# A change to a kernel

A Trainium2 kernel in raw Bass. Each change is traced through the code before it is run; then its result is given, and at the end why.

## The inputs

The reference program's inputs, by name, type and shape:

~~~text
L0_attn_hidden_states: float32 [2, 1024, 256]
L0_attn_Wqkv_w: float32 [4096, 256]
L0_attn_Wqkv_b: float32 [4096]
L0_attn_lambda_q1: float32 [128]
L0_attn_lambda_k1: float32 [128]
L0_attn_lambda_q2: float32 [128]
L0_attn_lambda_k2: float32 [128]
L0_attn_subln_w: float32 [256]
L0_attn_out_w: float32 [256, 2048]
L0_attn_out_b: float32 [256]
L0_ffn_W1: float32 [1024, 256]
L0_ffn_W2: float32 [256, 1024]
L0_ffn_W3: float32 [1024, 256]
L1_attn_Wq: float32 [256, 256]
L1_attn_bq: float32 [256]
L1_attn_Wk: float32 [256, 256]
L1_attn_bk: float32 [256]
L1_attn_Wv: float32 [256, 256]
L1_attn_bv: float32 [256]
L1_attn_Wo: float32 [256, 256]
L1_attn_bo: float32 [256]
L1_ffn_w12: float32 [8, 256, 256]
L1_ffn_w3: float32 [8, 256, 128]
L1_ffn_router_w: float32 [8, 256]
L1_ffn_expert_bias: float32 [8]
L1_ffn_sw1: float32 [1024, 256]
L1_ffn_sw2: float32 [1024, 256]
L1_ffn_sw3: float32 [256, 1024]
~~~

## The kernel

This version passes the check below. Parts that the changes do not touch are left out, as marked.

~~~python
from contextlib import ExitStack
import itertools
import numpy as np
import concourse.bass as bass
from concourse import mybir
F32 = mybir.dt.float32
F32R = mybir.dt.float32r
BF16 = mybir.dt.bfloat16
I32 = mybir.dt.int32
U32 = mybir.dt.uint32
ACT = mybir.ActivationFunctionType
ALU = mybir.AluOpType
AX = mybir.AxisListType
P = 128
B, T, HID = 2, 1024, 256
NT = T // P
KC = HID // P
HALF = 512
EPS = 1e-5
D0 = 128
GROUPS0 = 4
HEADS0 = 8
E0 = 2 * D0
LAMBDA_INIT = float(0.8 - 0.6 * np.exp(-0.3 * 1))
SCALE0 = float(D0 ** -0.5)
# ... lines 26 to 33 stand in the diff
DATA_ROW, LOW_ROW = 4, 36
PAIRS1 = HEADS1 // 2
K_PAIRS, Q_PAIRS = 4, 3
# ... lines 37 to 44 left out
MAX_ROW = 0
# ... lines 46 to 66 left out
def program(nc, d, ctx):
    def sem(name):
        return ctx.enter_context(nc.semaphore(name))
    def sb(name, shape, dt=F32, scope=ctx):
        return scope.enter_context(nc.sbuf_tensor(name, shape, dt))
    ps = [ctx.enter_context(nc.psum_tensor(f"ps{i}", [P, 2 * HALF], F32)) for i in range(4)]
# ... lines 73 to 75 left out
    X = sb("X", [P, NT, ROW])
    XT_h = sb("XT_h", [P, KC, T], F32R)
    XT_l = sb("XT_l", [P, KC, T], F32R)
    ident_r = sb("ident_r", [P, P], F32R)
    ident = ident_r[:].bitcast(F32)
# ... lines 81 to 84 left out
    eps_col = sb("eps_col", [P, 1])
# ... lines 86 to 88 left out
    neglam = sb("neglam", [P, 1])
    Wa_raw = sb("Wa_raw", [P, KC, PROJ0])
# ... lines 91 to 93 left out
    bva = sb("bva", [P, E0])
    st = sb("st", [P, NT, 6])
    mv = sb("mv", [P, NT, 2])
    sd = sb("sd", [P, NT])
    rstd = sb("rstd", [P, NT])
# ... lines 99 to 105 stand in the diff
        with ExitStack() as r:
            Xn = sb("Xn", [P, NT, HID], F32, r)
        Q_h = sb("Q_h", [P, 2, 2, T], F32R, s)
# ... lines 109 to 115 stand in the diff
        nmax = sb("nmax", [P, 4, 2], F32, s)
        lsum = sb("lsum", [P, 4, 2], F32, s)
# ... lines 118 to 124 stand in the diff
        Wo_l = sb("Wo_l", [P, 4, HID], F32R, s)
        with ExitStack() as r:
            ramp = sb("ramp", [P, HEADS1 * T // P], F32, r)
            ramp_hl = sb("ramp_hl", [P, 2, HEADS1 * T // P], F32R, r)
# ... lines 129 to 136 left out
        w2a, w2b = O[:, :, 2, :], O[:, :, 3, :]
        On = [sb(f"On{i}", [P, 2, E0], F32, s) for i in range(2)]
# ... lines 139 to 152 left out
        both = sb("both", [P, NT, EXPERTS], BF16, r)
# ... lines 154 to 223 left out
    wo_in = sem("wo_in")
# ... lines 225 to 245 left out
    wa_lo = sem("wa_lo")
# ... lines 247 to 251 left out
    s_ready = [sem("s_ready0"), sem("s_ready1")]
    nmax_ready = [sem("nmax_ready0"), sem("nmax_ready1")]
# ... lines 254 to 259 stand in the diff
    pt_lo = sem("pt_lo")
    pv_done = sem("pv_done")
    o_done = sem("o_done")
    sq_done = sem("sq_done")
# ... lines 264 to 270 stand in the diff
    ot_ps = sem("ot_ps")
    ot_hi = sem("ot_hi")
    ot_lo = sem("ot_lo")
# ... lines 274 to 359 left out
    def tile(i, n=P):
        return slice(i * n, (i + 1) * n)
# ... lines 362 to 366 left out
    def out_bank(t, alone):
        return ring[0] if alone and t % 2 else ps[3][:, HALF:]
    ORDER_LAST = (0, 1, 2, 3, 5, 7, 6, 4)
    def q_tile(n, last):
        return ORDER_LAST[n - NT] if last and n >= NT else n % NT
    def root_cols(a, half):
        return a.rearrange("p (h t) -> p h t", h=2)[:, :, tile(half, NT // 2)]
    def v_bank(t):
        return ps[3 - t % 2][:, HALF:HALF + E0]
# ... lines 376 to 388 stand in the diff
        return [("t", i) for i in (t + late,) if i < NT] + [("y", t - 1 + late)]
    def bank1(i):
        return ps[i // 2][:, tile(i % 2, HALF)]
# ... lines 392 to 428 left out
        kind, n = A_PIECES[j][0], int(A_PIECES[j][1])
# ... lines 430 to 440 left out
        kind, i, n = name[0], int(name[1]), int(name[2:] or 0)
# ... lines 442 to 455 left out
        for n, kb, a, z in piece:
# ... lines 457 to 491 left out
    def _(sp):
        def load_wa(g):
            sp.dma_start(Wa_raw[:], d["wa"][g]).then_inc(wa_in, 16)
# ... lines 495 to 497 left out
        def load_key_rows(b, p, cols, done):
            half, slot = p // 4, p % K_PAIRS
            for h in (2 * p, 2 * p + 1):
                at, heads = h % 2 * SLOT1, slice(h % 8 * D1, h % 8 * D1 + D1)
                for row, src in ((at + DATA_ROW, QK_h), (at + DATA_ROW + D1, QK_h), (at + LOW_ROW, QK_l)):
                    sp.dma_start(KS[row:row + D1, slot, cols].bitcast(F32),
                                 src[heads, 2 * half + 1, cols].bitcast(F32)).then_inc(done, 16)
# ... lines 505 to 525 left out
        def load_query_rows(b, p, cols, done):
            half, slot = p // 4, p % Q_PAIRS
            for h in (2 * p, 2 * p + 1):
                at, heads = h % 2 * SLOT1, slice(h % 8 * D1, h % 8 * D1 + D1)
                for row, src in ((at + DATA_ROW, QK_h), (at + DATA_ROW + D1, QK_l), (at + LOW_ROW, QK_h)):
                    sp.dma_start(QS[row:row + D1, 2 * slot + h % 2, cols].bitcast(F32),
                                   src[heads, 2 * half, cols].bitcast(F32)).then_inc(done, 16)
# ... lines 533 to 536 left out
        def load_queries(b, p):
            if p >= Q_PAIRS:
                sp.wait_ge(t_ready, TURNED1 * (PAIRS1 * b + p - Q_PAIRS + 1))
                sp.nop(nofuse=True)
            load_query_ones(p, qs_in[p % Q_PAIRS])
            if p == 4:
                sp.wait_ge(u_lo, 8 * b + 8)
                sp.nop(nofuse=True)
            load_query_rows(b, p, slice(0, T), qs_in[p % Q_PAIRS])
# ... lines 546 to 551 left out
                load_x_half(b, h)
        def load_x_half(b, h):
# ... lines 554 to 560 stand in the diff
                t = slice(q * (NT // STORES), (q + 1) * (NT // STORES))
                sp.dma_start(d["out"][b].rearrange("(t p) n -> p t n", p=P)[:, t], X[:, t, 0:HID]).then_inc(out_done, 16)
        def group_loads(b, g):
# ... lines 564 to 571 stand in the diff
        load_x_half(0, 1)
        sp.dma_start(Wa_raw[:, :, K_COLS], d["wa"][0][:, :, K_COLS]).then_inc(wk_in, 16)
        sp.dma_start(Wa_raw[:, :, 2 * D0:], d["wa"][0][:, :, 2 * D0:]).then_inc(wa_in, 16)
# ... lines 575 to 581 left out
        sp.dma_start(ramp[:], d["ramp"].rearrange("h (c n) -> (h c) n", n=HEADS1 * T // P)).then_inc(ramp_in, 16)
        sp.dma_start(d["krows"][0:2], d["ones"]).then_inc(rows_out, 16)
        sp.dma_start(d["qrows"], d["qconst"]).then_inc(rows_out, 16)
        for b in range(B):
# ... lines 586 to 592 left out
            if b == 0:
                sp.wait_ge(rows_ready, 2)
# ... lines 595 to 605 stand in the diff
            sp.wait_ge(pv_done, GROUPS0 * STEPS0 * (b + 1))
            for c in range(CH_F0):
# ... lines 608 to 624 left out
            sp.nop(nofuse=True)
# ... lines 626 to 633 left out
            for t in range(0, NT, 2):
                sp.dma_start(yg[:, t:t + 2], d["ys"][0:TOP * T].rearrange("(t p c) n -> p t (c n)", p=P, c=TOP)[:, t:t + 2]).then_inc(
# ... lines 636 to 641 left out
    def _(pe):
# ... lines 643 to 662 left out
        def project0(it, u):
            if isinstance(it, int) and it == 0:
                if u in (0, 4, UNITS0):
                    pe.wait_ge(wa_lo, 2 + (0, 4, UNITS0).index(u))
            elif u == 0:
                pe.wait_ge(wa_lo, 4 * it + 4)
# ... lines 669 to 683 left out
        def out_transpose(it, t, alone=False):
            pe.wait_ge(on_done, NT * it + t + 1)
# ... lines 686 to 691 left out
        def out_product(it, t):
            if t == 0:
                pe.wait_ge(wo_lo, it + 2)
            pe.wait_ge(ot_lo, NT * it + t + 1)
            for c in range(4):
                mm = pass3(pe, ring[t % 2 * 2 + 1][:, 0:HID], OT_h[t % 2][:, c, :], OT_l[t % 2][:, c, :], Wo_h[:, c, :],
                           Wo_l[:, c, :], c == 0, c == 3)
            mm.then_inc(y_mm, 1)
        def turn_w2(q):
# ... lines 701 to 706 left out
            nc.tensor.matmul(ps[3][:, HALF:], hada[:], Wo_h[:, n, :], start=True, stop=False)
            nc.tensor.matmul(ps[3][:, HALF:], hada[:], Wo_l[:, n, :], start=False, stop=True).then_inc(pre_pe, 1)
        def attn0_group(b, g, out, last):
            it = b * GROUPS0 + g
            def project_out(s, late):
                for kind, t in out0(s, late) if out else ():
                    if kind == "t":
                        out_transpose(it - 1, t)
                    else:
                        if t >= 2:
                            pe.wait_ge(y_added, 3 * NT * b + NT * (g - 1) + t - 1)
                        out_product(it - 1, t)
            def scores(n):
                h, i = n // NT, q_tile(n, last)
                if out and n == NT + NT // 2:
                    pe.wait_ge(y_added, 3 * NT * b + NT * g)
                if n == 0:
                    pe.wait_ge(pj_dve, UNITS_IT * it + UNITS0)
                for m in range(2):
                    if n >= 1:
                        pe.wait_ge(nmax_ready[m], STEPS0 * it + n)
                    for a, z in key_span(i):
                        mm = pass3(pe, ps[m][:, a:z], Q_h[:, h, m, tile(i)], Q_l[:, h, m, tile(i)],
                                   K_h[:, m, a:z], K_l[:, m, a:z], True, True)
                    mm.then_inc(s_ready[m], 1)
            def weigh_values(n):
                i = q_tile(n, last)
                if n < NT:
                    pe.wait_ge(v_lo, NT * it + n + 1)
                pe.wait_ge(pt_lo, STEPS0 * it + n + 1)
                if n >= 1:
                    pe.wait_ge(o_done, STEPS0 * it + n)
                for kb in range(i + 1):
                    mm = pass3(pe, ps[3][:, 0:E0], PT_h[n % 2][:, tile(kb)], PT_l[n % 2][:, tile(kb)], V_h[:, kb, :], V_l[:, kb, :],
                               kb == 0, kb == i)
                mm.then_inc(pv_done, 1)
            def transpose_p(n):
                if n >= 1:
                    pe.wait_ge(pt_lo, STEPS0 * it + n)
                pe.wait_ge(p_ready, STEPS0 * it + n + 1)
# ... lines 747 to 757 stand in the diff
                if s != NT:
                    scores(s)
# ... lines 760 to 767 stand in the diff
                if b == 0 and not out and s in W2_TURN:
                    turn_w2(W2_TURN.index(s))
            for kind, n in tail0(last):
                if kind == "u":
                    if n % 2 == 0 and n < 4:
                        pe.wait_ge(nmax_ready[n // 2], STEPS0 * it + STEPS0)
# ... lines 774 to 778 left out
                elif kind == "v":
                    weigh_values(n)
        def attn0_out(b):
            it = b * GROUPS0 + GROUPS0 - 1
# ... lines 783 to 962 left out
        def max_rows(b, p, half):
            G = PAIRS1 * b + p
# ... lines 965 to 976 left out
        def attn1_pair(b, p):
            G = PAIRS1 * b + p
# ... lines 979 to 998 left out
            def weigh_values(p, k):
                G = PAIRS1 * b + p
                pe.wait_ge(t_used, TURNED1 * G + max(v_needs(k)) + 1 + RING1)
                if k == 0:
                    pe.wait_ge(ots_done, G + 1)
                if k == 0 and p == 0:
                    pe.wait_ge(vb_done, NT * b + NT)
                for r, c, kb, n, q in v_group(k):
                    cut = P if kb == 2 * q + 1 else 0
                    j, off = T_AT[n, kb, q]
                    at = pt_slot(p, j) + off
                    mm = nc.tensor.matmul(bank1(6)[32 * c:32 * c + 32, n * 2 * P + cut:(n + 1) * 2 * P],
                                          Vs[:, kb, 2 * p + n, :], PT[:, at + cut:at + 2 * P], start=r == 0, stop=True,
                                          skip_group_check=True, tile_position=(0, 32 * c))
                mm.then_inc(pv1_done, 1)
            def output(G):
                pe.wait_ge(ots_done, G + 2)
                if p < PAIRS1:
                    pe.wait_ge(n_done, 4 * G + 8)
                else:
                    pe.wait_ge(o1_done, G)
                for blk in range(4):
                    mm = nc.tensor.transpose(bank1(7)[:, tile(blk)], OTs[:, tile(blk)], ident[:])
                mm.then_inc(o_ps, 1)
# ... lines 1023 to 1110 left out
    def _(act):
        def x_parts(b, k, h):
            for j in (2 * h, 2 * h + 1):
                act.wait_ge(xt_ps, LN_B // 2 * b + 4 * k + j + 1)
                nc.scalar.copy(XT_h[:, :, tile(j, 2 * P)], x_bank(k, j).rearrange("p (c n) -> p c n", c=KC)).then_inc(xt_hi, 1)
        def ln_sqrt(b, k, h):
            act.wait_ge(ln_ag, LN_B * b + NT * k + 4 * h + 4)
            nc.scalar.activation(sd[:, tile(h, 4)], mv[:, tile(h, 4), 1], ACT.Sqrt, bias=eps_col[:]).then_inc(ln_sd, 1)
        def split_wa(it, i):
            if i == 0:
                act.wait_ge(wa_in, 16 * it + 16)
                q = slice(2 * D0, UNITS0 // 2 * D0)
                nc.scalar.mul(Wa_raw[:, :, q], Wa_raw[:, :, q], SCALE0).then_inc(wa_scaled, 1)
                act.wait_ge(wa_scaled, it)
            part = (slice(None), i // 2, tile(i % 2, PROJ0 // 2))
            nc.scalar.copy(Wa_h[part], Wa_raw[part]).then_inc(wa_hi, 1)
# ... lines 1127 to 1130 left out
        def take0(it, u):
            if u < UNITS0:
                act.wait_ge(pj_mm, UNITS_IT * it + u + 1)
# ... lines 1134 to 1147 stand in the diff
        def take_w2(q):
            act.wait_ge(pre_pe, q + 1)
            nc.scalar.mul(w2a[:, tile(q, 2), :], ps[3][:, HALF:].rearrange("p (c n) -> p c n", c=2),
                          float((CH_F0 * P) ** -0.5)).then_inc(w2_ready, 1)
        def attn0_group(b, g, out, last):
            it = b * GROUPS0 + g
# ... lines 1154 to 1157 left out
            def high(n):
                w = (q_tile(n, last) + 1) * P
                act.wait_ge(pt_ps, STEPS0 * it + n + 1)
                if n >= 2:
                    act.wait_ge(pv_done, STEPS0 * it + n - 1)
                nc.scalar.copy(PT_h[n % 2][:, 0:w], ps[2][:, 0:w]).then_inc(pt_hi, 1)
            def squares(n):
                act.wait_ge(o_done, STEPS0 * it + n + 1)
                act.wait_ge(sq_done, STEPS0 * it + n + 1)
# ... lines 1167 to 1178 stand in the diff
                    nc.scalar.activation(e[:, 0:w], e[:, 0:w], ACT.Exp, scale=-1.0, bias=nmax[:, s % 4, m:m + 1],
                                         accum_out=lsum[:, s % 4, m:m + 1]).then_inc(exp_done[m], 1)
# ... lines 1181 to 1188 stand in the diff
                if s == STEPS0 - 1:
                    scale_ba(it + 1)
# ... lines 1191 to 1198 left out
            for kind, n in tail0(last):
                if kind == "u":
                    take0(it + 1, n)
                elif kind == "t":
# ... lines 1203 to 1222 stand in the diff
                out_high(it, t, True)
                if t >= NT // 2 and t % 2 == 0:
                    ffn_split(b, (t - NT // 2) // 2)
        def ffn_split(b, c):
# ... lines 1227 to 1229 left out
            nc.scalar.copy(Fw_h[c % FW_RING][:], Fw_raw[c % 2][:]).then_inc(fw_hi, 1)
        def silu(b, s):
            act.wait_ge(gate_mm, STEPS * b + s + 1)
            act.wait_ge(gu_used, STEPS * b + s + 1)
            nc.scalar.activation(silu_g[s % 2][:], ps[2 + s % 2][:, 0:HALF], ACT.Silu).then_inc(silu_done, 1)
        def hidden_high(b, s):
            act.wait_ge(down_mm, STEPS * b + s + 1)
            act.wait_ge(gu_used, STEPS * b + s + 3)
            nc.scalar.copy(H_h[s % H_RING][:], Hf[s % 2][:]).then_inc(h_hi, 1)
        def ffn(b, first, last, k):
            for s in range(first, last):
# ... lines 1241 to 1260 left out
        def split_experts(b, i):
# ... lines 1262 to 1264 left out
            for e in (2 * i, 2 * i + 1):
                nc.scalar.copy(E_h[:, e], E_raw[:, e]).then_inc(er_hi, 1)
        def routed(b):
            N = TILES * b
            for i in range(TILES + 4):
                k = i
                if k < TILES:
# ... lines 1272 to 1274 left out
                    nc.scalar.copy(xr_h[k % 2][:], xt_bank[k % 2][:, 0:HID].rearrange("p (c n) -> p c n", c=KC)).then_inc(rx_hi, 1)
                k = i - 3
                if 0 <= k < TILES:
# ... lines 1278 to 1280 left out
                    nc.scalar.copy(hr_h[k % 2][:], gated_bank(k)).then_inc(rh_hi, 1)
# ... lines 1282 to 1314 left out
        def attn1_pair(b, p):
            G = PAIRS1 * b + p
            for kind, n in slot1(p):
                if kind == "t":
# ... lines 1319 to 1322 left out
                    nc.scalar.activation(PT[:, at:at + HALF], bank1(RING1 + n % RING1), ACT.Exp,
                                         scale=SCALE1).then_inc(t_used, 1)
# ... lines 1325 to 1334 left out
        def router(b):
            act.wait_ge(lg_t, b + 1)
            nc.scalar.activation(ta[:], ps[1][:].rearrange("p (t n) -> p t n", t=NT)[:, :, 0:EXPERTS], ACT.Exp,
                                 scale=-1.0).then_inc(sig_exp, 1)
        def high_wa(cols, n, ready, scale=1.0):
# ... lines 1340 to 1347 left out
        for b in range(B):
# ... lines 1349 to 1364 left out
            for kind, n in FIRST1:
# ... lines 1366 to 1375 left out
                elif kind == "V":
                    act.wait_ge(v1_mm, NT * b + n + 1)
                    nc.scalar.copy(Vs[:, n, :, 0:D1], value1_bank(n).rearrange("p (h e) -> p h e", h=HEADS1)).then_inc(v1_done, 1)
# ... lines 1379 to 1383 left out
            nc.scalar.copy(Rw_h[:], Rw_raw[:]).then_inc(rw_hi, 1)
# ... lines 1385 to 1395 left out
    def _(dve):
# ... lines 1397 to 1413 left out
        def layernorm(b, k, h):
            n = 8 * b + 2 * k + h + 1
            dve.wait_ge(ln_sd, n)
            nc.vector.reciprocal(rstd[:, tile(h, 4)], sd[:, tile(h, 4)]).then_inc(ln_rs, 1)
            dve.wait_ge(ln_rs, n)
            for t in range(4 * h, 4 * h + 4):
                nc.vector.tensor_scalar(X[:, t, 0:HID], X[:, t, 0:HID], mv[:, t, 0:1], rstd[:, t:t + 1], ALU.subtract,
                                        ALU.mult).then_inc(ln_done, 1)
# ... lines 1422 to 1435 left out
        def take0(it, u):
            h, l = (K_h, K_l) if u < 4 else (Q_h, Q_l)
            at = (slice(None), u // 2) if u < 4 else (slice(None), (u - 4) // 4, (u - 4) // 2 % 2)
            at += (tile(u % 2, HALF),)
            dve.wait_ge(pj_hi, UNITS0 * it + u + 1)
# ... lines 1441 to 1459 stand in the diff
                                    OT_h[t % 2][:].bitcast(F32), ALU.subtract).then_inc(ot_lo, 1)
        def split_ramp():
# ... lines 1462 to 1465 left out
        def sum_w2(n):
# ... lines 1467 to 1474 left out
            nc.vector.tensor_tensor(o[:, :, n % 2], v[:, :, 0], v[:, :, 1], ALU.subtract if n % 2 else ALU.add).then_inc(pre_dve, 1)
        def low_w2(half):
            dve.wait_ge(pre_act, half + 2)
            nc.vector.tensor_tensor(Wo_l[:], w2b[:, tile(half, CH_F0 // 2)], Wo_h[:].bitcast(F32), ALU.subtract).then_inc(pre_dve, 1)
        def mask_parts(scores, negated, w):
# ... lines 1480 to 1482 left out
            added = bass.AP(zeros.tensor, zeros.offset, [list(zeros.ap[0]), [P, 2], [1, w // 2]])
            return *(a[:, 0:w].rearrange("p (c n) -> p c n", c=2) for a in (scores, negated)), added
        def attn0_group(b, g, out, last):
            it = b * GROUPS0 + g
            def project_out(s, late):
                for kind, t in out0(s, late) if out else ():
                    if kind == "t":
                        out_low(it - 1, t)
                    else:
                        dve.wait_ge(y_mm, NT * (it - 1) + t + 1)
                        nc.vector.tensor_tensor(X[:, t, 0:HID], ring[t % 2 * 2 + 1][:, 0:HID], X[:, t, 0:HID],
                                                ALU.add).then_inc(y_added, 1)
            def mix(n):
# ... lines 1496 to 1509 stand in the diff
                nc.vector.tensor_tensor(PT_l[n % 2][:, 0:w], ps[2][:, 0:w], PT_h[n % 2][:, 0:w].bitcast(F32),
                                        ALU.subtract).then_inc(pt_lo, 1)
            def output(n):
                dve.wait_ge(pv_done, STEPS0 * it + n + 1)
                nc.vector.tensor_scalar(O[:, q_tile(n, last), bass.ds(g % 2 * 2 + n // NT, 1), :],
# ... lines 1515 to 1546 stand in the diff
                        add_experts(b - 1, *{5: (0, 2), 6: (1, 0), 7: (1, 1), 13: (1, 2)}[s])
                    elif s >= 14:
# ... lines 1549 to 1556 left out
            mix(STEPS0 - 1)
            for kind, n in tail0(last):
                if kind == "u":
                    take0(it + 1, n)
                elif kind == "t":
# ... lines 1562 to 1579 stand in the diff
            def next_tile(t):
                if 1 <= t < NT - 1:
# ... lines 1582 to 1585 left out
        def gated(b, s):
            dve.wait_ge(silu_done, STEPS * b + s + 1)
            dve.wait_ge(up_mm, STEPS * b + s + 1)
            nc.vector.tensor_tensor(Hf[s % 2][:], ps[2 + s % 2][:, HALF:], silu_g[s % 2][:], ALU.mult).then_inc(gu_used, 1)
# ... lines 1590 to 1605 left out
        def take(b, h):
# ... lines 1607 to 1609 left out
            for t in range(4 * h, 4 * h + 4):
                ins = residual(b, 3, t, out_tile(t))
            ins.then_inc(y_taken, 1)
# ... lines 1613 to 1621 left out
        def add_experts(b, h, part):
# ... lines 1623 to 1627 left out
            for t in range(4 * h, 4 * h + 4) if part < TOP else ():
                if part:
                    dve.wait_ge(y_first, NT * b + t + 1)
                ins = nc.vector.scalar_tensor_tensor(out=X[:, t, 0:HID], in0=yg[:, t, part * HID:(part + 1) * HID],
                                                     scalar=share[:, part, t:t + 1], in1=X[:, t, 0:HID], op0=ALU.mult, op1=ALU.add)
                ins.then_inc(z_done if part and not shared_last else y_first, 1)
# ... lines 1634 to 1714 left out
        def row_max(G, j):
# ... lines 1716 to 1719 left out
            for n, i, a, z in parts:
# ... lines 1721 to 1723 left out
                if z == (i + 1) * P:
                    ins = nc.vector.tensor_tensor_reduce(out=masked[:, j % RING1, cols], in0=scores,
                                                         in1=causal[:, CAUSAL - (z - a):], scale=-1.0, scalar=3e38, op0=ALU.add,
                                                         op1=ALU.min, accum_out=dst)
                else:
                    ins = nc.vector.tensor_reduce(dst, scores, AX.X, ALU.max, negate=True)
                at += z - a
            ins.then_inc(a_used, 1)
        def max_cols(G, h):
# ... lines 1733 to 1737 left out
            high, low = (nmax1_cols[:, tiles, MAX_ROW + i::SLOT1] for i in range(2))
# ... lines 1739 to 1741 left out
        def attn1_pair(b, p):
            G = PAIRS1 * b + p
            def output(G, p):
                turned = bank1(7).rearrange("p (k c e) -> p k c e", k=4, c=4)
                dve.wait_ge(o_ps, G + 1)
                nc.vector.reciprocal(rsum1[:], turned[:, :, :, D1]).then_inc(rs1_done, 1)
                dve.wait_ge(rs1_done, G + 1)
                for n in range(2):
                    dst = O1[:, :, tile(2 * p + n, D1)].rearrange("p (c k) e -> p k c e", k=2)
                    blocks = tile(n, 2)
                    if n:
                        dst = dst[:, :, ::-1]
                    ins = nc.vector.tensor_tensor(dst, turned[:, blocks, :, 0:D1],
                                                  rsum1[:, blocks].unsqueeze(3).to_broadcast([P, 2, 4, D1]), ALU.mult)
                ins.then_inc(o1_done, 1)
# ... lines 1757 to 1848 left out
        def low_wa(n, cols, scale=None):
            dve.wait_ge(wa_hi, n)
            raw, high = Wa_raw[:, :, cols], Wa_h[:, :, cols].bitcast(F32)
# ... lines 1852 to 1855 left out
        def lambdas():
# ... lines 1857 to 1860 left out
            for k in range(2):
                nc.vector.tensor_tensor_reduce(out=lam_prod[:, k, :], in0=lam_in[:, 2 * k, :], in1=lam_in[:, 2 * k + 1, :],
                                               scale=1.0, scalar=0.0, op0=ALU.mult, op1=ALU.add,
# ... lines 1864 to 1872 left out
        low_wa(4, V_COLS).then_inc(wa_lo, 1)
        for b in range(B):
# ... lines 1875 to 1882 left out
            if b == 0:
                dve.wait_ge(pre_act, 1)
                nc.vector.scalar_tensor_tensor(out=neglam[:], in0=lam_exp[:, 1:2], scalar=-LAMBDA_INIT, in1=lam_exp[:, 0:1],
                                               op0=ALU.add, op1=ALU.subtract).then_inc(pre_dve, 1)
# ... lines 1887 to 1926 left out
    def _(pool):
        def low(dst, full, high):
            return nc.gpsimd.tensor_tensor(dst, full, high.bitcast(F32), ALU.subtract)
        def split_wa(it, i):
            pool.wait_ge(wa_hi, 4 * it + i + 1)
            part = (slice(None), i // 2, tile(i % 2, PROJ0 // 2))
            low(Wa_l[part], Wa_raw[part], Wa_h[part]).then_inc(wa_lo, 1)
        def scale_wo(it):
# ... lines 1935 to 1962 stand in the diff
                    scale_wo(it)
# ... lines 1964 to 1970 stand in the diff
                pool.nop(nofuse=True)
# ... lines 1972 to 1975 left out
            low(Fw_l[c % FW_RING][:], Fw_raw[c % 2][:], Fw_h[c % FW_RING][:]).then_inc(fw_lo, 1)
        def last_normalise(b, t):
            it, g = b * GROUPS0 + GROUPS0 - 1, GROUPS0 - 1
            if t in (2, NT // 2):
                pool.wait_ge(or_done, 2 * it + t // (NT // 2) + 1)
                pool.nop(nofuse=True)
            pool.wait_ge(ot_ps, NT * it + max(2, t - 1))
            pool.nop(nofuse=True)
            for h in range(2):
                root = NT + t if h else ORDER_LAST[t]
                ins = nc.gpsimd.tensor_scalar(On[t % 2][:, h, :], O[:, ORDER_LAST[t], g % 2 * 2 + h, :],
                                              orstd[:, root:root + 1], 1.0, ALU.mult, ALU.mult)
            ins.then_inc(on_done, 1)
# ... lines 1989 to 1992 left out
        def add_bias(row):
            nc.gpsimd.tensor_tensor(X[:, :, 0:HID], X[:, :, 0:HID], rows_bc[:, row, :].unsqueeze(1).to_broadcast([P, NT, HID]),
                                    ALU.add).then_inc(xb_done, 1)
# ... lines 1996 to 2005 left out
        def split_wb(it):
            pool.wait_ge(wb_hi, it + 1)
            low(Wb_l[:], Wb_raw[:], Wb_h[:]).then_inc(wb_lo, 1)
# ... lines 2009 to 2017 left out
        for b in range(B):
# ... lines 2019 to 2025 left out
            pool.wait_ge(y_added, 3 * NT * b + (GROUPS0 - 2) * NT)
# ... lines 2027 to 2031 left out
            low(Wv_l[:], Wv_raw[:], Wv_h[:]).then_inc(wv_lo, 1)
# ... lines 2033 to 2070 left out
def kernel(**inputs):
# ... lines 2072 to 2077 left out
    w, bias = a["L0_attn_Wqkv_w"], a["L0_attn_Wqkv_b"]
# ... lines 2079 to 2141 left out
~~~

## The check

Each version is built for the chip and then run in the instruction-level simulator with its race detector on. The run must end, and the outputs must be finite and agree with the reference within bounds. A version can fail by a data race, a semaphore race, a deadlock, NaN or inf, wrong values, a read of memory that it has not written, or a refusal by the build. The simulator fills memory that was never written with NaN and refuses most reads of bytes that still belong to an earlier tile.

## Change 1, to the kernel above

~~~diff
--- before.py
+++ after.py
@@ -26,8 +26,10 @@
 PROJ0 = 2 * D0 + 2 * 2 * D0 + E0
 UNITS0 = 12
 SPLIT_STEPS = (8, 9, 10, 11)
-ON_STEPS = {7: (2,), 8: (3, 4), 9: (5, 6), 10: (7,)}
+ON_STEPS = {3: (0,), 4: (1,), 7: (2,), 8: (3, 4), 9: (5, 6), 10: (7,)}
 STEPS0 = 2 * NT
+E1_RING = 3
+TURN_LAG, WEIGH_LAG = 3, 4
 CAUSAL = HALF + P
 HEADS1, D1 = 16, 16
 SLOT1 = 64
@@ -99,7 +101,7 @@
     with ExitStack() as s:
         O = sb("O", [P, NT, 4, E0], F32, s)
         ssq = sb("ssq", [P, 2 * STEPS0], F32, s)
-        orms = sb("orms", [P, 2, STEPS0], F32, s)
+        orms = sb("orms", [P, STEPS0], F32, s)
         orstd = sb("orstd", [P, STEPS0], F32, s)
         K_h = sb("K_h", [P, 2, T], F32R, s)
         K_l = sb("K_l", [P, 2, T], F32R, s)
@@ -109,7 +111,7 @@
         Q_l = sb("Q_l", [P, 2, 2, T], F32R, s)
         V_h = sb("V_h", [P, NT, E0], F32R, s)
         V_l = sb("V_l", [P, NT, E0], F32R, s)
-        E1 = [sb(f"E1_{i}", [P, T], F32, s) for i in range(2)]
+        E1 = [sb(f"E1_{i}", [P, T], F32, s) for i in range(E1_RING)]
         E2 = [sb(f"E2_{i}", [P, T], F32, s) for i in range(2)]
         PT_h = [sb(f"PT_h{i}", [P, T], F32R, s) for i in range(2)]
         PT_l = [sb(f"PT_l{i}", [P, T], F32R, s) for i in range(2)]
@@ -118,7 +120,7 @@
         rsum = sb("rsum", [P, 8, 2], F32, s)
         mixc = sb("mixc", [P, 4], F32, s)
         sq_junk = sb("sq_junk", [P, E0], BF16, s)
-        Wo_raw = sb("Wo_raw", [P, 4, HID], F32, s)
+        Wo_raw = Wa_raw[:, 0].rearrange("p (c n) -> p c n", n=HID)
         with ExitStack() as r:
             yg = sb("yg", [P, NT, TOP * HID], F32, r)
         Wo_h = sb("Wo_h", [P, 4, HID], F32R, s)
@@ -254,6 +256,7 @@
     exp_done = [sem("exp_done0"), sem("exp_done1")]
     rsum_ready = sem("rsum_ready")
     mix_ready = sem("mix_ready")
+    mix_scaled = sem("mix_scaled")
     p_ready = sem("p_ready")
     pt_ps = sem("pt_ps")
     pt_hi = sem("pt_hi")
@@ -264,7 +267,6 @@
     wo_scaled = sem("wo_scaled")
     wo_hi = sem("wo_hi")
     wo_lo = sem("wo_lo")
-    or_var = sem("or_var")
     or_act = sem("or_act")
     or_done = sem("or_done")
     on_done = sem("on_done")
@@ -376,13 +378,13 @@
     def tail0(last):
         u = [("u", i) for i in range(UNITS0)]
         if last:
-            return [("t", STEPS0 - 2), ("r", 0), ("v", STEPS0 - 3), ("n", 0), ("n", 1), ("t", STEPS0 - 1), ("o", 0),
-                    ("v", STEPS0 - 2), ("o", 1), ("v", STEPS0 - 1)]
-        return [("t", STEPS0 - 2), *u[0:2], ("v", STEPS0 - 3), *u[2:4], ("t", STEPS0 - 1), ("v", STEPS0 - 2), ("r", 0),
-                *u[4:9], ("v", STEPS0 - 1), *u[9:10], ("r", 1), *u[10:]]
+            return [("t", STEPS0 - 3), ("v", STEPS0 - 4), ("t", STEPS0 - 2), ("r", 0), ("v", STEPS0 - 3), ("n", 0), ("n", 1),
+                    ("t", STEPS0 - 1), ("o", 0), ("v", STEPS0 - 2), ("o", 1), ("v", STEPS0 - 1)]
+        return [("t", STEPS0 - 3), *u[0:2], ("v", STEPS0 - 4), *u[2:4], ("t", STEPS0 - 2), ("v", STEPS0 - 3), ("r", 0),
+                *u[4:6], ("t", STEPS0 - 1), ("v", STEPS0 - 2), *u[6:9], ("v", STEPS0 - 1), *u[9:10], ("r", 1), *u[10:]]
     def out0(s, late):
         t = 2 * (s - NT) + 1
-        if s == NT - 1:
+        if s == NT - 2:
             return [] if late else [("t", 0)]
         if not NT <= s < NT + NT // 2:
             return []
@@ -554,7 +556,14 @@
             sp.dma_start(Xn[:, tile(h, NT // 2)], d["x"][b].rearrange("(t p) n -> p t n", p=P)[:, tile(h, NT // 2)]).then_inc(x_in[h], 16)
         def next_wa(b, g):
             sp.wait_ge(wa_lo, 4 * (b * GROUPS0 + g) + 4)
+            sp.nop(nofuse=True)
+            sp.wait_ge(wo_lo, b * GROUPS0 + g + 1)
+            sp.nop(nofuse=True)
             load_wa(g + 1)
+        def load_wo(b, g):
+            sp.wait_ge(wa_lo, 4 * (b * GROUPS0 + g) + 8)
+            sp.nop(nofuse=True)
+            sp.dma_start(Wo_raw, d["wo0"][g]).then_inc(wo_in, 16)
         def store(b):
             for q in range(STORES):
                 sp.wait_ge(ln_done, LN_B * b + LN_B - NT + (q + 1) * (NT // STORES))
@@ -564,8 +573,6 @@
             it = b * GROUPS0 + g
             sp.wait_ge(pj_dve, it * UNITS_IT + UNITS_IT)
             sp.nop(nofuse=True)
-            sp.wait_ge(wo_lo, it + 1)
-            sp.dma_start(Wo_raw[:], d["wo0"][g]).then_inc(wo_in, 16)
             load_ba(g + 1)
         load_x_half(0, 0)
         sp.dma_start(ident_raw[:], d["ident"]).then_inc(ident_in, 16)
@@ -595,11 +602,14 @@
                 for i in range(2):
                     sp.dma_start(d["krows"][2 + i].rearrange("h (c n) -> (h c) n", n=HEADS1 * T // P),
                                  ramp_hl[:, i].bitcast(F32)).then_inc(rows_out, 16)
+            load_wo(b, 0)
+            if b == 0:
                 sp.wait_ge(w2_ready, 4)
                 sp.dma_start(d["w2s"].rearrange("c p n -> p c n"), w2a).then_inc(rows_out, 16)
             with sp.Fori(1, GROUPS0) as g:
                 next_wa(b, g)
                 group_loads(b, g)
+                load_wo(b, g)
             if b == 0:
                 sp.wait_ge(rows_out, 80)
             sp.dma_start(d["xs"], d["xs0"]).then_inc(xs_init, 16)
@@ -747,11 +757,11 @@
                 if n == NT // 2:
                     pe.wait_ge(pj_dve, UNITS_IT * it + UNITS_IT)
                 for kb in range(q_tile(n, last) + 1):
-                    mm = nc.tensor.transpose(ps[2][:, tile(kb)], E1[n % 2][:, tile(kb)], ident[:])
+                    mm = nc.tensor.transpose(ps[2][:, tile(kb)], E1[n % E1_RING][:, tile(kb)], ident[:])
                 mm.then_inc(pt_ps, 1)
             for s in range(STEPS0):
-                if s >= 2:
-                    transpose_p(s - 2)
+                if s >= TURN_LAG:
+                    transpose_p(s - TURN_LAG)
                 if s == 0:
                     for t in v_tiles(s):
                         project0(it, UNITS0 + t)
@@ -760,8 +770,8 @@
                 for t in v_tiles(s) if s else ():
                     project0(it, UNITS0 + t)
                 project_out(s, 0)
-                if s >= 3:
-                    weigh_values(s - 3)
+                if s >= WEIGH_LAG:
+                    weigh_values(s - WEIGH_LAG)
                 if s == NT:
                     scores(s)
                 project_out(s, 1)
@@ -1134,14 +1144,23 @@
                 dst = K_h[:, u // 2, tile(u % 2, HALF)] if u < 4 else \
                     Q_h[:, (u - 4) // 4, (u - 4) // 2 % 2, tile(u % 2, HALF)]
                 nc.scalar.activation(dst, ring[u % 4], ACT.Identity, bias=ba[:, u // 2:u // 2 + 1]).then_inc(pj_hi, 1)
-        def out_root(it, half):
-            act.wait_ge(or_var, 2 * it + half + 1)
-            nc.scalar.activation(root_cols(orms[:, 1], half), root_cols(orms[:, 0], half), ACT.Sqrt).then_inc(or_act, 1)
+        def out_root(it, g, half):
+            act.wait_ge(sq_done, STEPS0 * it + (STEPS0 if half else STEPS0 - NT // 2) + 1)
+            nc.scalar.activation(root_cols(orms[:], half), root_cols(ssq[:, bass.ds(g % 2 * STEPS0, STEPS0)], half), ACT.Sqrt,
+                                 scale=1.0 / E0, bias=eps_col[:]).then_inc(or_act, 1)
         def out_high(it, t, alone=False):
             if t >= 2:
                 act.wait_ge(y_mm, NT * it + t - 1)
             act.wait_ge(ot_ps, NT * it + t + 1)
             nc.scalar.copy(OT_h[t % 2][:], out_bank(t, alone).rearrange("p (c n) -> p c n", c=4)).then_inc(ot_hi, 1)
+        def out_normalise(it, g, t):
+            if t == 0:
+                act.wait_ge(or_done, 2 * it + 1)
+            for h in range(2):
+                root = h * NT + t
+                ins = nc.scalar.activation(On[t % 2][:, h:h + 1, :], O[:, t, bass.ds(g % 2 * 2 + h, 1), :], ACT.Copy,
+                                           scale=orstd[:, root:root + 1])
+            ins.then_inc(on_done, 1)
         def high_w2(half):
             act.wait_ge(pre_dve, W2_SUMMED)
             nc.scalar.copy(Wo_h[:], w2b[:, tile(half, CH_F0 // 2)]).then_inc(pre_act, 1)
@@ -1167,12 +1186,12 @@
                 nc.scalar.activation(sq_junk[:].unsqueeze(1), O[:, q_tile(n, last), bass.ds(g % 2 * 2 + n // NT, 1), :], ACT.Square,
                                      accum_out=ssq[:, bass.ds(g % 2 * STEPS0 + n, 1)]).then_inc(sq_done, 1)
             for s in range(STEPS0):
-                if s >= 2:
-                    high(s - 2)
+                if s >= TURN_LAG:
+                    high(s - TURN_LAG)
                 w = (q_tile(s, last) + 1) * P
                 if s == NT:
                     project_out(s, 0)
-                for m, e in ((0, E1[s % 2]), (1, E2[s % 2])):
+                for m, e in ((0, E1[s % E1_RING]), (1, E2[s % 2])):
                     if m == 1 and s != NT:
                         project_out(s, 0)
                     act.wait_ge(nmax_ready[m], STEPS0 * it + s + 1)
@@ -1181,8 +1200,8 @@
                 for t in v_tiles(s):
                     act.wait_ge(pj_dve, UNITS_IT * it + UNITS0 + t + 1)
                     nc.scalar.copy(V_h[:, t, :], O[:, t, bass.ds(g % 2 * 2 + 1, 1), :]).then_inc(v_hi, 1)
-                if s >= 4:
-                    squares(s - 4)
+                if s > WEIGH_LAG:
+                    squares(s - WEIGH_LAG - 1)
                 project_out(s, 1)
                 if s in SPLIT_STEPS:
                     split_wa(it + 1, SPLIT_STEPS.index(s))
@@ -1203,20 +1222,22 @@
                     high(n)
                 elif kind == "o":
                     out_high(it, n, True)
+                elif kind == "n":
+                    out_normalise(it, g, n)
                 elif kind == "r":
                     if n == 1:
                         squares(STEPS0 - 1)
-                    out_root(it, n)
+                    out_root(it, g, n)
                 elif kind == "v":
                     if n == STEPS0 - (3 if last else 2):
                         if out:
                             act.wait_ge(y_mm, NT * it)
                         act.wait_ge(wo_scaled, KC * it + KC)
-                        nc.scalar.copy(Wo_h[:], Wo_raw[:]).then_inc(wo_hi, 1)
+                        nc.scalar.copy(Wo_h[:], Wo_raw).then_inc(wo_hi, 1)
                     squares(n - 1)
             if last:
                 squares(STEPS0 - 1)
-                out_root(it, 1)
+                out_root(it, g, 1)
         def attn0_out(b):
             it = b * GROUPS0 + GROUPS0 - 1
             for t in range(2, NT):
@@ -1441,19 +1462,10 @@
             nc.vector.scalar_tensor_tensor(out=l[at], in0=ring[u % 4], scalar=ba[:, u // 2:u // 2 + 1],
                                            in1=h[at].bitcast(F32), op0=ALU.add,
                                            op1=ALU.subtract).then_inc(pj_dve, 1)
-        def out_mean(it, g, half):
-            dve.wait_ge(sq_done, STEPS0 * it + (STEPS0 if half else STEPS0 - NT // 2) + 1)
-            nc.vector.tensor_scalar(root_cols(orms[:, 0], half), root_cols(ssq[:, bass.ds(g % 2 * STEPS0, STEPS0)], half),
-                                    1.0 / E0, EPS, ALU.mult, ALU.add).then_inc(or_var, 1)
         def out_rstd(it, half):
             dve.wait_ge(or_act, 2 * it + half + 1)
-            nc.vector.reciprocal(root_cols(orstd[:], half), root_cols(orms[:, 1], half)).then_inc(or_done, 1)
+            nc.vector.reciprocal(root_cols(orstd[:], half), root_cols(orms[:], half)).then_inc(or_done, 1)
             dve.wait_ge(or_done, 2 * it + half + 1)
-        def out_normalise(it, g, t):
-            for h in range(2):
-                ins = nc.vector.tensor_scalar(On[t % 2][:, h:h + 1, :], O[:, t, bass.ds(g % 2 * 2 + h, 1), :],
-                                              orstd[:, h * NT + t:h * NT + t + 1], None, ALU.mult)
-            ins.then_inc(on_done, 1)
         def out_low(it, t, alone=False):
             dve.wait_ge(ot_hi, NT * it + t + 1)
             nc.vector.tensor_tensor(OT_l[t % 2][:], out_bank(t, alone).rearrange("p (c n) -> p c n", c=4),
@@ -1496,14 +1508,8 @@
                 dve.wait_ge(exp_done[1], STEPS0 * it + n + 1)
                 nc.vector.reciprocal(rsum[:, n % 8, :], lsum[:, n % 4, :]).then_inc(rsum_ready, 1)
                 dve.wait_ge(rsum_ready, STEPS0 * it + n + 1)
-                nc.vector.scalar_tensor_tensor(out=mixc[:, n % 4:n % 4 + 1], in0=rsum[:, n % 8, 1:2],
-                                               scalar=lsum[:, n % 4, 0:1], in1=neglam[:], op0=ALU.mult,
-                                               op1=ALU.mult).then_inc(mix_ready, 1)
-                w = (q_tile(n, last) + 1) * P
-                e1, e2 = E1[n % 2][:, 0:w], E2[n % 2][:, 0:w]
-                dve.wait_ge(mix_ready, STEPS0 * it + n + 1)
-                nc.vector.scalar_tensor_tensor(out=e1, in0=e2, scalar=mixc[:, n % 4:n % 4 + 1], in1=e1, op0=ALU.mult,
-                                               op1=ALU.add).then_inc(p_ready, 1)
+                nc.vector.tensor_scalar(mixc[:, n % 4:n % 4 + 1], rsum[:, n % 8, 1:2], lsum[:, n % 4, 0:1], neglam[:],
+                                        ALU.mult, ALU.mult).then_inc(mix_ready, 1)
             def low(n):
                 w = (q_tile(n, last) + 1) * P
                 dve.wait_ge(pt_hi, STEPS0 * it + n + 1)
@@ -1515,32 +1521,34 @@
                                         ps[3][:, 0:E0].unsqueeze(1), rsum[:, n % 8, 0:1], None,
                                         ALU.mult).then_inc(o_done, 1)
             for s in range(STEPS0):
+                if s >= 1:
+                    mix(s - 1)
                 if out and s == 2:
                     if last:
                         dve.wait_ge(xb_done, 2 * b + 1)
                     else:
                         dve.wait_ge(xd_in, 16 * b + 16)
-                if s >= 2:
-                    low(s - 2)
+                if s >= TURN_LAG:
+                    low(s - TURN_LAG)
                 if s == NT:
                     project_out(s, 0)
-                    output(s - 3)
-                for m, e in ((0, E1[s % 2]), (1, E2[s % 2])):
+                    output(s - WEIGH_LAG)
+                for m, e in ((0, E1[s % E1_RING]), (1, E2[s % 2])):
+                    if m == 1 and s >= 2:
+                        dve.wait_ge(p_ready, STEPS0 * it + s - 1)
                     dve.wait_ge(s_ready[m], STEPS0 * it + s + 1)
                     dve.nop(nofuse=True)
                     scores, negated, added = mask_parts(ps[m], e, (q_tile(s, last) + 1) * P)
                     nc.vector.tensor_tensor_reduce(out=negated, in0=scores, in1=added, scale=-1.0, scalar=3e38, op0=ALU.add,
                                                    op1=ALU.min, accum_out=nmax[:, s % 4, m:m + 1]).then_inc(nmax_ready[m], 1)
-                if s >= 1:
-                    mix(s - 1)
                 for t in v_tiles(s):
                     dve.wait_ge(pj_mm, UNITS_IT * it + UNITS0 + t + 1)
                     nc.vector.tensor_tensor(O[:, t, bass.ds(g % 2 * 2 + 1, 1), :], v_bank(t).unsqueeze(1),
                                             bva[:].unsqueeze(1), ALU.add).then_inc(pj_dve, 1)
                 if s != NT:
                     project_out(s, 0)
-                    if s >= 3:
-                        output(s - 3)
+                    if s >= WEIGH_LAG:
+                        output(s - WEIGH_LAG)
                 project_out(s, 1)
                 if b and not out:
                     if s in (5, 6, 7, 13):
@@ -1562,18 +1570,13 @@
                     low(n)
                 elif kind == "o":
                     out_low(it, n, True)
-                elif kind == "r":
-                    out_mean(it, g, n)
-                    if not last:
-                        out_rstd(it, n)
-                elif kind == "n":
-                    if n == 0:
-                        out_rstd(it, 0)
-                    out_normalise(it, g, n)
+                elif kind == "r" and not last:
+                    out_rstd(it, n)
+                elif kind == "n" and n == 0:
+                    out_rstd(it, 0)
                 elif kind == "v":
                     output(n)
             if last:
-                out_mean(it, g, 1)
                 out_rstd(it, 1)
         def attn0_out(b):
             it = b * GROUPS0 + GROUPS0 - 1
@@ -1935,28 +1938,34 @@
             pool.wait_ge(wo_in, 16 * it + 16)
             pool.nop(nofuse=True)
             for c in range(KC):
-                w = Wo_raw[:].rearrange("p (h c) n -> p c h n", c=KC)[:, c]
+                w = Wo_raw.rearrange("p (h c) n -> p c h n", c=KC)[:, c]
                 nc.gpsimd.tensor_scalar(w, w, subln[:, c:c + 1], 1.0, ALU.mult, ALU.mult).then_inc(wo_scaled, 1)
         def out_normalise(it, g, t):
-            if t >= 2:
+            if t == 0:
+                pool.wait_ge(or_done, 2 * it + 2)
+                pool.nop(nofuse=True)
+            elif t >= 2:
                 pool.wait_ge(ot_ps, NT * it + t - 1)
                 pool.nop(nofuse=True)
             scales = orstd[:].rearrange("p (h t) -> p h t", h=2)[:, :, t:t + 1].to_broadcast([P, 2, E0])
             nc.gpsimd.tensor_tensor(On[t % 2][:], O[:, t, bass.ds(g % 2 * 2, 2), :], scales, ALU.mult).then_inc(on_done, 1)
         def attn0_group(b, g, out, last):
             it = b * GROUPS0 + g
-            if out:
-                pool.wait_ge(or_done, 2 * it)
+            for n in range(STEPS0):
+                for t in ON_STEPS.get(n, ()) if out else ():
+                    out_normalise(it - 1, g + 1, t)
+                w = (q_tile(n, last) + 1) * P
+                e1, e2 = E1[n % E1_RING][:, 0:w], E2[n % 2][:, 0:w]
+                pool.wait_ge(mix_ready, STEPS0 * it + n + 1)
                 pool.nop(nofuse=True)
-                for t in range(2):
-                    out_normalise(it - 1, g + 1, t)
-            for n in range(STEPS0):
+                nc.gpsimd.tensor_scalar(e2, e2, mixc[:, n % 4:n % 4 + 1], 1.0, ALU.mult,
+                                        ALU.mult).then_inc(mix_scaled, 1)
+                pool.wait_ge(mix_scaled, STEPS0 * it + n + 1)
+                nc.gpsimd.tensor_tensor(e1, e1, e2, ALU.add).then_inc(p_ready, 1)
                 for t in v_tiles(n):
                     pool.wait_ge(v_hi, NT * it + t + 1)
                     low(V_l[:, t, :].unsqueeze(1), O[:, t, bass.ds(g % 2 * 2 + 1, 1), :],
                         V_h[:, t, :].unsqueeze(1)).then_inc(v_lo, 1)
-                for t in ON_STEPS.get(n, ()) if out else ():
-                    out_normalise(it - 1, g + 1, t)
                 if n in SPLIT_STEPS:
                     split_wa(it + 1, SPLIT_STEPS.index(n))
                 if last and n == STEPS0 - 2:
@@ -1964,7 +1973,7 @@
             if not last:
                 scale_wo(it)
             pool.wait_ge(wo_hi, it + 1)
-            low(Wo_l[:], Wo_raw[:], Wo_h[:]).then_inc(wo_lo, 1)
+            low(Wo_l[:], Wo_raw, Wo_h[:]).then_inc(wo_lo, 1)
         def ffn_split(b, c):
             if c in EARLY:
                 pool.wait_ge(fw_in[c % 2], CHUNKS * 16 * b + (c + 2 - c % 2) * 16)
~~~

### Trace

1. Hunks in diff order, with what each touches.
- Constants: `ON_STEPS` gains steps 3 and 4; `E1_RING = 3`, `TURN_LAG = 3`, `WEIGH_LAG = 4`.
- SBUF: `orms` halves, `E1` gets a third buffer, and `Wo_raw` becomes a view of `Wa_raw[:, 0]`.
- Semaphores: `mix_scaled` is added and `or_var` removed.
- `tail0` gains ("t", 13) and ("v", 12); `out0` moves tile 0 from step 7 to step 6.
- SP: `next_wa` also waits on `wo_lo`; `load_wo` waits `wa_lo` at 4·it+8.
- PE: the transpose and weigh lags grow by one.
- ACT: `out_root` absorbs the mean, a new `out_normalise` appears, and the lags move.
- DVE: `out_mean` and `out_normalise` go, `mix` only forms `mixc` and moves to the top of a step, and a `p_ready` wait is added.
- Pool: it now does the E1/E2 mix, and its `or_done` wait moves to t == 0.

2. Space and shape. PROJ0 = 256+512+256 = 1024, so `Wa_raw[:, 0]` is [P, 1024], viewed as [P, 4, 256]. `E1` adds 4096 bytes, `Wo_raw` frees 4096 and `orms` frees 64. `yg` and `Wo_h` still start at one common address, because `Wo_raw` stood before both. Growth is −64 bytes.

3. Does the Wo load destroy Wa bytes still needed? In group `it`, pool runs `split_wa(it + 1, i)` at steps 8 to 11, each adding 1 to `wa_lo`. `project0` waits 4·it+4 for group it, so after these four the count is 4(it+1)+4 = 4·it+8, the value `load_wo` awaits. Each pool split follows `wa_hi`, so the ACT read, and the in-place scaling before it, are behind it too. For it=0 the wait is 8, for it=7 it is 36; the splits run in every group.

4. Does the next Wa load destroy Wo? `out_product(it)` waits `wo_lo` at it+2, so the count runs one ahead of the groups and it+1 means group it−1 is finished. That increment is on pool's `low(Wo_l[:], Wo_raw, ...)`, which waited `wo_hi`, so ACT's copy is finished too. `next_wa` now carries this wait before `load_wa(g + 1)`. At it=0 the wait is for 1; where that first increment is made is left out. `sq_done` likewise runs one ahead (`squares(n)` waits n+1 before its own increment).

5. Could SP close a cycle? Group it: wa load, then `pj_dve`, then `wa_lo` 4·it+8. The splits need only `wa_in` of the load already issued. `scale_wo` waits `wo_in` after step 15, or near step 14 in the last group, and pool has passed step 11 by then. The w2s store now waits behind `load_wo(b, 0)`, still inside group 0's progress; O slot 2 is next written by group 1's `output`, and any wait tying that to the store is not among the printed lines. No cycle through SP appears.

6. E1 slots. DVE writes E1[s%3] at step s; the last reader is `transpose_p(s-3)`. PE issues it before `scores(s)`, whose matmul raises `s_ready`, and the Trainium skill says matmuls start and complete in program order on TensorE. For s=3, slot 0: transpose 0 precedes scores 3. For s=8, `scores` comes later still. In a new group, slot 0 was last n=15, transposed in the tail.

7. E2 slots. At step s, DVE writes E2[s%2], last used by pool at n=s−2. `dve.wait_ge(p_ready, STEPS0 * it + s - 1)` counts n=0..s−2. At s=0 and 1 there is no such wait: the old n=14 and 15 were followed by `transpose_p`, which waited `p_ready`, then by the new scores. Closed through PE.

8. Pool's own read after write: `tensor_scalar` writes e2 with `mix_scaled`, and the add follows `pool.wait_ge(mix_scaled, STEPS0 * it + n + 1)`. `mixc[n%4]` is rewritten by mix(n+4) at step n+5; step n+4 already waited for pool n+2. Across groups, slot 0 (n=12) is covered by the wait at step 15 for n=13, and slot 2 (n=14) by the tail transposes. `mixc` is rsum·lsum·neglam, the old product; both pointer scalars are fp32.

9. Is mix(s−1) before the mask of s a cycle? It waits exp(s−1), which needs the nmax of step s−1. No. `lsum[s%4]` is rewritten by ACT after nmax(s), which DVE issues behind mix(s−4), long since waited on through `mix_ready`, pool and `p_ready`.

10. Pool's normalise against PE. n=3: `or_done` 2·it' + 2, set in the former tail. PE step 6 transposes t=0. n=7, t=2: `ot_ps` 1, from step 6, whose needs are p_ready 4 (pool n=3) and nmax of step 5 (pool n=3). n=8: t=3 and t=4 want `ot_ps` 2 and 3, from PE step 8 early and late; late needs `on_done` 3, from the top of pool n=7. n=9: wants 4 and 5, from PE step 9, served by pool n=8. n=10: wants 6, from PE step 10 early, served by n=9. DVE step 10 waits pool n=8, step 12 waits n=10. No cycle.

11. Does out_transpose(0) at step 6 collide with a V tile? Even tiles use `ps[3][:, HALF:]`, the transposes' bank. Formerly the wait for all `pj_dve` in `transpose_p(4)` stood at PE step 6, ahead of out_transpose at 7; now it stands at step 7, after out_transpose at 6. The old position shows all V tiles are projected by step 5. `scores(6)` waits nmax of DVE step 5, behind V reads of steps 0 to 4. Only an even V tile at step 5 would escape, unless `out_transpose` waits itself. `v_tiles` and the rest of `out_transpose` are left out. This is an open risk; eight tiles at two a step from step 0 would end at step 3.

12. Tails. PT slots: `high(14)` waits pv 12, and v12 now precedes t14. Squares: the loop ends at squares(10), then v12 gives 11, v13 gives 12, and so on to r1 or the end for 15. `out_root` half 0 waits 13 with the offset of one, so squares 0..11: v12 supplies that in both orders. In the last tail, ACT's n0 waits `or_done`, raised by DVE's n0 after output(13); PE has v13 before it.

13. New ACT operands. Sqrt with scale 1/E0 and `eps_col` equals the old mean plus EPS, if `eps_col` holds EPS as its layernorm use implies. `ACT.Copy` with a [P,1] scale: the Trainium skill says ACTIVATE takes per-partition scale operands. `On` slots are free because ACT waited `ot_ps` for the earlier tiles 6 and 7. `on_done` changes writer to ACT for t=0,1; pool resumes after `ot_ps` reaches 2, so the increments stay ordered. `orms` is read by reciprocal after `or_act`.

14. Weighing: no printed line yields a fault. The riskiest new access is the Wo DMA into `Wa_raw[:, 0]`, closed by `sp.wait_ge(wa_lo, 4 * (b * GROUPS0 + g) + 8)` and, on the way back, by the `wo_lo` wait. What remains is the `ps[3]` bank at step 6, a possible race resting on unseen lines, and less so the first `wo_lo` count. The forecast is that the version passes.

Verdict before the run: it passes the check (chance of passing: 77 in 100).

### Result

The version failed with a data race.

~~~text
PsumBankConflict: PSUM bank conflict (core 0): PE WRITE(ps0) and the earlier DVE READ(ps0) both use PSUM bank 1, partitions 0-31, and nothing orders them: the earlier instruction is DVE instruction #251 and engine PE is only synchronized with DVE instructions through #250.
Prior Instruction I-18065 : DVE TENSOR_TENSOR_REDUCE_ADD_MIN out=[dt.float32@E1_1_set:[[1024, 128], [1, 1024]], dt.float32@nmax_set+6:[[8, 128], [1, 1]]] in=[dt.float32@ps0_set:[[1024, 128], [1, 1024]], dt.bfloat16@causal_set:[[640, 128], [128, 2], [1, 512]], 300000000000000000000000000000000000000, -1] isa_opcode=175 verify=True op_name=TENSOR_TENSOR_REDUCE_ADD_MIN rd1_en=True subdim=0 shape=CustomDveShape.STT imm2=0.0 row=2 perf_max=0 stateful=False 
Current Instruction I-1765 :  PE Matmult wait:S[ot_lo]>=R[PE_tmp_1681] out=[dt.float32@ps0_set+512:[[1024, 128], [1, 256]]] in=[dt.float32r@Wo_h_set:[[1024, 128], [1, 256]], dt.float32r@OT_h0_set:[[512, 128], [1, 128]]] start_tensor_calc=True stop_tensor_calc=False tile_size=(128, 128) tile_position=(0, 0) 
~~~

## Trying a fix

PE wrote the upper bank of `ps0` (`ps0_set+512`, from `OT_h0`), waiting on `ot_lo`. Prior DVE #251 writes `E1_1` and `nmax_set+6`, so s%3=1, s%4=3 and m=0: the mask of step 7.
The writer is `out_product(it - 1, 0)` at step 8, where `project_out` precedes `scores(8)` and its `nmax_ready` wait. Formerly tile 0's `out_low` followed mask 7, so its `ot_lo` covered it. `if s == NT - 2:` moved `out_low` to step 6. `transpose_p` waits also stopped covering mask 7: at step 8, `pt_lo` reaches only `low(4)`, which precedes it.
The repair needs count `STEPS0 * it + NT` of `nmax_ready[0]` before product 0. This keeps the earlier transpose. Product 1 comes after `scores(8)`, later products likewise; the tail has its own waits.

~~~diff
--- before.py
+++ after.py
@@ -724,4 +724,6 @@
                         out_transpose(it - 1, t)
                     else:
+                        if t == 0:
+                            pe.wait_ge(nmax_ready[0], STEPS0 * it + NT)
                         if t >= 2:
                             pe.wait_ge(y_added, 3 * NT * b + NT * (g - 1) + t - 1)
~~~

The eighth `nmax_ready[0]` increment of the group is raised by the reported read itself, so the bank is free when product 0 starts. That mask needs only PE work up to step 7, and `scores(8)` waits for the same count soon after, so no cycle arises. The ninth increment needs `scores(8)`, behind this wait. The remaining risk is a hidden fault in later groups or in the next phase, after `E1` grew and `Wo_raw` moved. Chance of passing: 76 in 100.

The patched version passed the check.

The patched version passed, which bears out the missing order; it was not run on a chip. The wait cures the fault. It gives up the overlap of product 0 with the first mask of step 7, and keeps the whole change; `scores(8)` awaits the same count just afterwards. The message shows that the product writes this bank, though the definition of `ring` is left out; that "the tail has its own waits" for these products rests partly on left-out lines. The printed lines show no other place to mend.

## Why change 1 failed

The rule, from the message and the Trainium skill's PSUM page, is that accesses of two engines to one PSUM bank and quadrant must be ordered. Before the change this order came from two waits made for other data: `ot_lo` for tile 0, and `p_ready` in `transpose_p(6)`, raised by `mix(6)` behind the masks of step 7. The page reports `PSUM_COLLISION` and wrong reads when a TensorE write and a VectorE read overlap, so the fault can give wrong results on a chip too.

The trace in hindsight. No step visited the bank that `out_product` writes. Step 10 followed the moved transpose only for deadlock ("No cycle"), and step 11 checked only `ps[3][:, HALF:]`. Step 6 even noted "For s=8, `scores` comes later still" without asking what PE writes before it. Step 14's "no printed line yields a fault" was therefore false.

The printed code pointed to it, though the definition of `ring` is left out: `out_product` writes `ring[t % 2 * 2 + 1]`, and `scores` waits `y_added` at `n == NT + NT // 2`, where score tiles in the ordinary order pass 512 columns, which suggests that these products share the score banks. Listing the DVE work behind `ot_lo` and `p_ready` before and after the change would have exposed the gap.

The open risk of step 11 is unchanged in the patched version, where no race was reported. The recounted `on_done`, `ot_ps` and `p_ready` values of step 10 hold.

To carry over. When a change of pipeline lag moves a producer earlier or behind a different engine, list which earlier accesses to shared memory each old wait also covered, and check that each later conflicting access by another engine, to the same bytes or to the same PSUM bank and quadrant, is still ordered after them.
